# A change to a kernel

A Trainium2 kernel in Tile for eight cores. Each change is traced through the code before it is run; then its result is given, and at the end why.

## The inputs

From the reference program:

~~~python
kernel_name = 'mk_cond_seq_d1_seqx_r2_3b6518'
_drawn_inputs = setup_float32
def setup_float32(seed: int=0):
    np.random.seed(seed)
    _w = jnp.asarray
    def _rec_inputs():
        import jax
        import jax.numpy as jnp
        _rk = jax.random.key(0)
        x = -0.000125 + 0.9999 * jax.random.normal(jax.random.fold_in(_rk, 1), (4, 1024, 1024), jnp.float32)
        _lenS = 1024 - jax.random.randint(jax.random.fold_in(_rk, 7), (4,), 0, max(1, 1024 // 4) + 1, jnp.int32)
        _lenS2 = 1024 - jax.random.randint(jax.random.fold_in(_rk, 8), (4,), 0, max(1, 1024 // 4) + 1, jnp.int32)
        cond_2048 = 0.00782532 + 1.00527 * jax.random.normal(jax.random.fold_in(_rk, 11), (4, 1024), jnp.float32)
        return (x, cond_2048)
    x, cond_2048 = _rec_inputs()
    def _L0_cond_setup():
        import jax, jax.numpy as jnp
        import numpy as np
        B, T, LATENT, FFN, TEMB = (4, 2048, 128, 512, 1024)
        D = 8 * LATENT
        LN_EPS = 1e-05
        def _layernorm(h, g, b):
            mu = jnp.mean(h, axis=-1, keepdims=True)
            var = jnp.mean(jnp.square(h - mu), axis=-1, keepdims=True)
            return (h - mu) * jax.lax.rsqrt(var + LN_EPS) * g + b
        key = jax.random.key(0)
        ks = jax.random.split(key, 12)
        s1 = 1.0 / np.sqrt(LATENT)
        s2 = 1.0 / np.sqrt(FFN)
        sd = 1.0 / np.sqrt(D)
        st = 1.0 / np.sqrt(TEMB)
        return {'x': jax.random.normal(ks[0], (B, T, D), dtype=jnp.float32), 'emb': jax.random.normal(ks[1], (B, TEMB), dtype=jnp.float32), 'W1': jax.random.uniform(ks[2], (8, LATENT, FFN), jnp.float32, -s1, s1), 'b1': jax.random.uniform(ks[3], (8, FFN), jnp.float32, -s1, s1), 'W2': jax.random.uniform(ks[4], (8, FFN, LATENT), jnp.float32, -s2, s2), 'b2': jax.random.uniform(ks[5], (8, LATENT), jnp.float32, -s2, s2), 'emb_W': jax.random.uniform(ks[6], (TEMB, 2 * D), jnp.float32, -st, st), 'emb_b': jax.random.uniform(ks[7], (2 * D,), jnp.float32, -st, st), 'ln_g': jnp.ones((D,), jnp.float32), 'ln_b': jnp.zeros((D,), jnp.float32), 'out_W': jax.random.uniform(ks[8], (D, D), jnp.float32, -sd, sd), 'out_b': jax.random.uniform(ks[9], (D,), jnp.float32, -sd, sd)}
    _L0_cond_all = _L0_cond_setup()
    _L0_cond_in = {k: v for k, v in _L0_cond_all.items() if k in ('W1', 'b1', 'W2', 'b2', 'emb_W', 'emb_b', 'ln_g', 'ln_b', 'out_W', 'out_b')}
    del _L0_cond_all
    return {'x': x, 'cond_2048': cond_2048, 'L0_cond_W1': _L0_cond_in['W1'], 'L0_cond_b1': _L0_cond_in['b1'], 'L0_cond_W2': _L0_cond_in['W2'], 'L0_cond_b2': _L0_cond_in['b2'], 'L0_cond_emb_W': _L0_cond_in['emb_W'], 'L0_cond_emb_b': _L0_cond_in['emb_b'], 'L0_cond_ln_g': _L0_cond_in['ln_g'], 'L0_cond_ln_b': _L0_cond_in['ln_b'], 'L0_cond_out_W': _L0_cond_in['out_W'], 'L0_cond_out_b': _L0_cond_in['out_b']}
def setup_float32(seed=0):
    import zlib
    import numpy as np
    out = dict(_drawn_inputs(seed))
    spreads = {'L0_cond_ln_g': (1.0, 0.2), 'L0_cond_ln_b': (0.0, 0.1)}
    factors = {'L0_cond_emb_b': 6.371, 'L0_cond_out_b': 3.407}
    for name, (base, spread) in spreads.items():
        noise = np.random.default_rng([zlib.crc32(name.encode()), seed]).standard_normal(out[name].shape)
        drawn = base * np.exp(spread * noise) if base else spread * noise
        out[name] = jnp.asarray(drawn.astype(out[name].dtype))
    for name, factor in factors.items():
        out[name] = (out[name] * factor).astype(out[name].dtype)
    return out
def setup_inputs():
    return {k: jnp.asarray(v).astype(jnp.bfloat16) for k, v in setup_float32(0).items()}
~~~

## The kernel

This version passes the check below. Lines that stand in the diff are not repeated here, as marked.

~~~python
# ... lines 1 to 5 stand in the diff
    logical_to_physical_core_id,
)
BF = mybir.dt.bfloat16
F32 = mybir.dt.float32
ACT = mybir.ActivationFunctionType
# ... lines 11 to 28 stand in the diff
        tc.sbuf_pool(name="work", bufs=2) as wp,
# ... lines 30 to 254 stand in the diff
                    phys = [
                        logical_to_physical_core_id(base + s, arm.node_id_4, trn_type="TRN2")
# ... lines 257 to 338 stand in the diff
~~~

## The check

Each version is built for the chip and then run in the instruction-level simulator with its race detector on. The run must end, and the outputs must be finite and agree with the reference within bounds. A version can fail by a data race, a semaphore race, a deadlock, NaN or inf, wrong values, a read of memory that it has not written, or a refusal by the build. The simulator fills memory that was never written with NaN and refuses most reads of bytes that still belong to an earlier tile. Tile gives a tile its slot at its first write; tiles of one tag take their slots in the order in which the code first writes them, while other ready work may be reordered; a deadlock over slots is found when the kernel is built.

## Change 1, to the kernel above

~~~diff
--- before.py
+++ after.py
@@ -1,5 +1,5 @@
 import numpy as np
-from concourse import bass, mybir
+from concourse import bass, masks, mybir
 from concourse.libnrt import (
     PhysicalAddress,
     get_dma_mask_from_physical,
@@ -11,18 +11,60 @@
 ALU = mybir.AluOpType
 ET = mybir.EngineType
 ALL = ("core_a", "core_b", "hbm")
+GROUPS = [[0], [1, 2], [3]]
+DVE_BIAS = {(0, 1), (0, 3), (0, 5), (0, 7)}
+LAT = 0.25
 def input_shard_spec():
     return {
         "x": (("core_a", "core_b"), "hbm", None),
         "L0_cond_emb_W": (None, ALL),
         "L0_cond_emb_b": (ALL,),
     }
+class Plan:
+    def __init__(self, slots):
+        self.tasks = {}
+        self.slots = slots
+    def add(self, name, eng, dur, deps, prio, fn, take=None, free=None, at=0.0):
+        self.tasks[name] = dict(
+            name=name, eng=eng, dur=dur, deps=deps, prio=prio, fn=fn, take=take, free=free, at=at
+        )
+    def order(self):
+        end, free_at, out = {}, {}, []
+        released = {k: [0.0] * n for k, n in self.slots.items()}
+        todo = dict(self.tasks)
+        while todo:
+            best = None
+            for n, t in todo.items():
+                if any(d not in end for d in t["deps"]):
+                    continue
+                r = t["at"]
+                for d in t["deps"]:
+                    r = max(r, end[d] + (LAT if self.tasks[d]["eng"] != t["eng"] else 0.0))
+                if t["take"]:
+                    if not released[t["take"]]:
+                        continue
+                    r = max(r, released[t["take"]][0])
+                s = max(r, free_at.get(t["eng"], 0.0))
+                key = (round(s, 2), t["prio"], n)
+                if best is None or key < best[0]:
+                    best = (key, s, n)
+            _, s, n = best
+            t = todo.pop(n)
+            if t["take"]:
+                released[t["take"]].pop(0)
+            end[n] = s + t["dur"]
+            free_at[t["eng"]] = end[n]
+            if t["free"]:
+                released[t["free"]].append(end[n] + LAT)
+                released[t["free"]].sort()
+            out.append((s, n))
+        return [n for _, n in out], end
 def kernel(tc, ins, outs):
     nc = tc.nc
     x = ins["x"]
     out = outs[0][:, :, :].rearrange("b t d -> (b t) d").rearrange("(r t p) d -> p r t d", r=8, p=128)
     W1, W2 = ins["L0_cond_W1"], ins["L0_cond_W2"]
-    oW = ins["L0_cond_out_W"]
+    oWv = ins["L0_cond_out_W"][:, :].rearrange("(k p) n -> p k n", p=128)
     EPS = 1e-5
     with (
         tc.sbuf_pool(name="const", bufs=1) as cp,
@@ -30,225 +72,318 @@
         tc.psum_pool(name="ps", bufs=2) as ps,
     ):
         xt = [cp.tile([128, 1024], BF, name=f"xt{t}") for t in range(4)]
-        xT = [cp.tile([128, 8, 128], BF, name=f"xT{t}") for t in range(4)]
-        xTg = [cp.tile([128, 8, 256], BF, name=f"xTg{g}") for g in range(2)]
+        xTg = [cp.tile([128, 8, 128 * len(G)], BF, name=f"xTg{g}") for g, G in enumerate(GROUPS)]
         w1 = [cp.tile([128, 2, 512], BF, name=f"w1_{i}") for i in range(4)]
         w2 = [cp.tile([128, 2, 4, 128], BF, name=f"w2_{i}") for i in range(4)]
         ow = [cp.tile([128, 8, 512], BF, name=f"ow{h}") for h in range(2)]
         ew = cp.tile([128, 8, 256], BF, name="ew")
-        rows = {n: cp.tile([1, 1024], BF, name=f"row_{n}") for n in ("b2", "ob", "g", "b")}
+        b2row = cp.tile([1, 1024], BF, name="b2row")
         embb = cp.tile([1, 256], BF, name="embb")
-        cnd = cp.tile([32, 128], BF, name="cnd")
+        cgb = cp.tile([48, 128], BF, name="cgb")
         b1n = cp.tile([8, 512], BF, name="b1n")
         ident = cp.tile([128, 128], BF, name="ident")
         ones = cp.tile([1, 128], BF, name="ones")
-        halves = cp.tile([1, 128], BF, name="halves")
-        mhalf = cp.tile([128, 1], F32, name="mhalf")
-        bc = {n: cp.tile([128, 1024], BF, name=f"bc_{n}") for n in ("b2", "ob", "g", "b")}
+        b2bc = cp.tile([128, 1024], BF, name="b2bc")
+        obbc = cp.tile([128, 1024], BF, name="obbc")
         b1T = cp.tile([128, 4, 8], F32, name="b1T")
         cT = cp.tile([128, 4, 8], F32, name="cT")
         ct = cp.tile([128, 4, 8], F32, name="ct")
+        gbh = cp.tile([128, 16], F32, name="gbh")
         semb = cp.tile([128, 8, 4, 2], BF, name="semb")
         esrc = cp.tile([8, 256], BF, name="esrc")
         edst = cp.tile([1, 8, 256], BF, name="edst")
-        Abc = cp.tile([128, 1024], BF, name="Abc")
-        Cbc = cp.tile([128, 1024], BF, name="Cbc")
-        xb = [cp.tile([128, 1024], BF, name=f"xb{t}") for t in range(4)]
+        Acol = cp.tile([128, 8], F32, name="Acol")
+        Ccol = cp.tile([128, 8], F32, name="Ccol")
+        ysb = [cp.tile([128, 1024], BF, name=f"ysb{t}") for t in range(4)]
+        st = [cp.tile([128, 2, 6], F32, name=f"st{t}") for t in range(4)]
+        mv = [cp.tile([128, 2], F32, name=f"mv{t}") for t in range(4)]
+        rs = [cp.tile([128, 1], F32, name=f"rs{t}") for t in range(4)]
+        vT = [cp.tile([128, 8, 128], BF, name=f"vT{t}") for t in range(4)]
+        sT = [cp.tile([128, 8, 128], BF, name=f"sT{t}") for t in range(4)]
         osb = [[cp.tile([128, 512], BF, name=f"osb{t}_{h}") for h in range(2)] for t in range(4)]
         big = cp.tile([128, 4, 2, 8, 512], BF, name="big")
-        tid = nc.inline_tensor(np.eye(128, dtype=np.float32), name="ident_tab")
         with (
-            tc.manual_schedule(
-                engines={ET.PE, ET.Activation, ET.DVE, ET.Pool, ET.SP}
-            ),
+            tc.manual_schedule(engines={ET.PE, ET.Activation, ET.DVE, ET.Pool, ET.SP}),
             tc.collective(
-                replica_groups=[list(range(8))],
-                shared_outs=[big[:], edst[:]],
-                sems=9,
+                replica_groups=[list(range(8))], shared_outs=[big[:], edst[:]], sems=9
             ) as cc,
         ):
-            nc.gpsimd.dma_start(out=ident[:], in_=tid[:])
+            def ld_w(i):
+                nc.sync.dma_start(out=w1[i][:], in_=W1[2 * i : 2 * i + 2].rearrange("e l f -> l e f"))
+                nc.sync.dma_start(
+                    out=w2[i][:], in_=W2[2 * i : 2 * i + 2].rearrange("e (p c) l -> p e c l", c=4)
+                )
+            def ld_x(t):
+                nc.sync.dma_start(out=xt[t][:], in_=x[0, t * 128 : t * 128 + 128, :])
             nc.scalar.dma_start(
-                out=cnd[:],
-                in_=ins["cond_2048"][:, :].rearrange("b (c p) -> (b c) p", p=128),
+                out=cgb[0:32, :], in_=ins["cond_2048"][:, :].rearrange("b (c p) -> (b c) p", p=128)
             )
-            nc.scalar.dma_start(out=rows["b2"][:], in_=ins["L0_cond_b2"][:, :].flatten().unsqueeze(0))
             nc.scalar.dma_start(out=b1n[:], in_=ins["L0_cond_b1"][:, :])
-            nc.scalar.dma_start(out=embb[:], in_=ins["L0_cond_emb_b"][:].unsqueeze(0))
-            nc.sync.dma_start(out=xt[0][:], in_=x[0, 0:128, :])
-            nc.sync.dma_start(out=xt[1][:], in_=x[0, 128:256, :])
+            nc.scalar.dma_start(out=b2row[:], in_=ins["L0_cond_b2"][:, :].flatten().unsqueeze(0))
+            nc.scalar.preload_act_table(ACT.Gelu)
+            ld_x(0)
+            nc.vector.memset(ones[:], 1.0)
+            masks.make_identity(nc, ident[:])
+            ld_w(0)
+            nc.gpsimd.dma_start(
+                out=cgb[32:40, :], in_=ins["L0_cond_ln_g"][:].rearrange("(c p) -> c p", p=128)
+            )
+            nc.gpsimd.dma_start(
+                out=cgb[40:48, :], in_=ins["L0_cond_ln_b"][:].rearrange("(c p) -> c p", p=128)
+            )
+            nc.gpsimd.dma_start(out=embb[:], in_=ins["L0_cond_emb_b"][:].unsqueeze(0))
+            ld_w(1)
+            ld_x(1)
+            ld_w(2)
             nc.sync.dma_start(
                 out=ew[:], in_=ins["L0_cond_emb_W"][:, :].rearrange("(c p) n -> p c n", p=128)
             )
-            for i in range(4):
-                nc.sync.dma_start(
-                    out=w1[i][:], in_=W1[2 * i : 2 * i + 2].rearrange("e l f -> l e f")
+            ld_w(3)
+            ld_x(2)
+            ld_x(3)
+            nc.sync.dma_start(
+                out=obbc[:], in_=ins["L0_cond_out_b"][:].unsqueeze(0).broadcast_to([128, 1024])
+            )
+            P = Plan({"h": 3, "y": 2, "o": 2, "t": 1, "hT": 6})
+            add = P.add
+            xat = [3.0, 7.0, 13.0, 13.8]
+            wat = [4.6, 6.2, 8.6, 11.8]
+            tl = {}
+            def b2b(h):
+                def pe():
+                    p = tl["b2", h] = ps.tile([128, 512], F32, name="o", tag="o")
+                    nc.tensor.matmul(
+                        p[:], lhsT=ones[:], rhs=b2row[:, h * 512 : h * 512 + 512], start=True, stop=True
+                    )
+                def ev():
+                    nc.scalar.copy(b2bc[:, h * 512 : h * 512 + 512], tl["b2", h][:])
+                add(f"b2p{h}", "PE", 0.43, [], 0, pe, take="o", at=2.6)
+                add(f"b2e{h}", "ACT", 0.48, [f"b2p{h}"], 0, ev, free="o")
+            def cnd_pe():
+                p = tl["cnd"] = ps.tile([128, 80], BF, name="tp", tag="t", bufs=1)
+                nc.tensor.transpose(p[:, 0:48], cgb[:], ident[0:48, 0:48])
+                for c in range(4):
+                    nc.tensor.transpose(p[:, 48 + 8 * c : 56 + 8 * c], b1n[:, c::4], ident[0:8, 0:8])
+            def cnd_ev():
+                p = tl["cnd"]
+                nc.vector.tensor_copy(b1T[:], p[:, 48:80].rearrange("p (c e) -> p c e", c=4))
+                nc.vector.tensor_scalar(
+                    cT[:], p[:, 0:32].rearrange("p (b c) -> p b c", b=4), 0.5, None, ALU.mult
                 )
-                nc.sync.dma_start(
-                    out=w2[i][:],
-                    in_=W2[2 * i : 2 * i + 2].rearrange("e (p c) l -> p e c l", c=4),
+                nc.vector.tensor_scalar(gbh[:], p[:, 32:48], 0.5, None, ALU.mult)
+            def semb_ev():
+                for d in range(2):
+                    nc.vector.scalar_tensor_tensor(
+                        semb[:, :, :, d].rearrange("p c b -> p b c"), ct[:], 1.0, cT[:], ALU.add, ALU.mult
+                    )
+            b2b(0)
+            b2b(1)
+            add("cndp", "PE", 0.4, [], 0, cnd_pe, take="t", at=3.2)
+            add("cnde", "DVE", 0.4, ["cndp"], 0, cnd_ev, free="t")
+            add("cndt", "ACT", 0.2, ["cnde"], 0, lambda: nc.scalar.activation(ct[:], cT[:], ACT.Tanh))
+            add("semb", "DVE", 0.3, ["cndt"], 5, semb_ev)
+            def eo_pe():
+                p = tl["eo"] = ps.tile([8, 256], F32, name="o", tag="o")
+                for c in range(8):
+                    nc.tensor.matmul(
+                        p[:], lhsT=semb[:, c].rearrange("p b d -> p (b d)"), rhs=ew[:, c, :],
+                        start=(c == 0), stop=False,
+                    )
+                nc.tensor.matmul(p[:], lhsT=ones[:, 0:8], rhs=embb[:], start=False, stop=True)
+            def eo_send():
+                inc = cc.remote_dma_broadcast_einops(
+                    edst[:], esrc[:], remote_sem=cc.sems[8],
+                    rearrange="R (S p) c -> S p R c", sizes={"p": 1},
                 )
-            nc.gpsimd.dma_start(out=rows["ob"][:], in_=ins["L0_cond_out_b"][:].unsqueeze(0))
-            nc.gpsimd.dma_start(out=rows["g"][:], in_=ins["L0_cond_ln_g"][:].unsqueeze(0))
-            nc.gpsimd.dma_start(out=rows["b"][:], in_=ins["L0_cond_ln_b"][:].unsqueeze(0))
-            oWv = oW[:, :].rearrange("(k p) n -> p k n", p=128)
-            nc.sync.dma_start(out=xt[2][:], in_=x[0, 256:384, :])
-            nc.sync.dma_start(out=xt[3][:], in_=x[0, 384:512, :])
-            nc.sync.dma_start(out=ow[0][:], in_=oWv[:, :, 0:512])
-            nc.sync.dma_start(out=ow[1][:], in_=oWv[:, :, 512:1024])
-            nc.vector.memset(ones[:], 1.0)
-            nc.vector.memset(halves[:], 0.5)
-            nc.vector.memset(mhalf[:], -0.5)
-            def bcast(n):
+                cc.wait_inc(cc.sems[8], inc, acquire=[edst[:]])
                 for h in range(2):
-                    p = ps.tile([128, 512], F32, name="o", tag="o")
+                    nc.gpsimd.memset(ow[h][0:1, 0, 0:1], 0.0)
+                for h in range(2):
+                    nc.sync.dma_start(out=ow[h][:], in_=oWv[:, :, h * 512 : h * 512 + 512])
+            def col_pe():
+                p = tl["col"] = ps.tile([128, 16], F32, name="o", tag="o")
+                ef = edst[:].rearrange("p r c -> p (r c)")
+                for j in range(16):
                     nc.tensor.matmul(
-                        p[:], lhsT=ones[:], rhs=rows[n][:, h * 512 : h * 512 + 512],
+                        p[:, j : j + 1], lhsT=ef[:, j * 128 : j * 128 + 128], rhs=ones[:, 0:1],
                         start=True, stop=True,
                     )
-                    nc.scalar.copy(bc[n][:, h * 512 : h * 512 + 512], p[:])
-            pt = ps.tile([128, 64], BF, name="tp", tag="t", bufs=1)
-            nc.tensor.transpose(pt[:, 0:32], cnd[:], ident[0:32, 0:32])
-            for c in range(4):
-                nc.tensor.transpose(
-                    pt[:, 32 + 8 * c : 40 + 8 * c], b1n[:, c::4], ident[0:8, 0:8]
-                )
-            nc.vector.tensor_scalar(
-                cT[:], pt[:, 0:32].rearrange("p (b c) -> p b c", b=4), 0.5, None, ALU.mult
-            )
-            nc.vector.tensor_copy(b1T[:], pt[:, 32:64].rearrange("p (c e) -> p c e", c=4))
-            nc.scalar.activation(ct[:], cT[:], ACT.Tanh)
-            for d in range(2):
-                nc.vector.scalar_tensor_tensor(
-                    semb[:, :, :, d].rearrange("p c b -> p b c"), ct[:], 1.0, cT[:], ALU.add, ALU.mult
-                )
+            def col_ev():
+                p = tl["col"]
+                nc.vector.scalar_tensor_tensor(Acol[:], p[:, 0:8], 1.0, gbh[:, 0:8], ALU.add, ALU.mult)
+                nc.vector.scalar_tensor_tensor(Ccol[:], p[:, 0:8], 1.0, gbh[:, 8:16], ALU.add, ALU.mult)
+                nc.vector.scalar_tensor_tensor(Ccol[:], p[:, 8:16], 0.5, Ccol[:], ALU.mult, ALU.add)
+            add("eop", "PE", 1.2, ["semb"], -5, eo_pe, take="o", at=9.9)
+            add("eoe", "DVE", 0.33, ["eop"], -5, lambda: nc.vector.tensor_copy(esrc[:], tl["eo"][:]), free="o")
+            add("eos", "Pool", 1.4, ["eoe"], -5, eo_send)
+            add("colp", "PE", 0.8, ["eos"], -5, col_pe, take="o", at=14.8)
+            add("cole", "DVE", 0.5, ["colp"], -5, col_ev, free="o")
+            tile_g = {t: (g, j) for g, G in enumerate(GROUPS) for j, t in enumerate(G)}
             def xpose(t):
-                p = ps.tile([128, 8, 128], BF, name="tp", tag="t", bufs=1)
-                for e in range(8):
-                    nc.tensor.transpose(p[:, e, :], xt[t][:, e * 128 : e * 128 + 128], ident[:])
-                dst = xTg[t // 2][:, :, (t % 2) * 128 : (t % 2) * 128 + 128]
-                if t % 2 == 0:
-                    nc.vector.tensor_copy(dst, p[:])
-                else:
-                    nc.scalar.copy(dst, p[:])
-            bcast("b2")
-            xpose(0)
-            xpose(1)
-            pe = ps.tile([8, 256], F32, name="o", tag="o")
-            for c in range(8):
-                nc.tensor.matmul(
-                    pe[:], lhsT=semb[:, c].rearrange("p b d -> p (b d)"), rhs=ew[:, c, :],
-                    start=(c == 0), stop=False,
-                )
-            nc.tensor.matmul(pe[:], lhsT=ones[:, 0:8], rhs=embb[:], start=False, stop=True)
-            nc.vector.tensor_copy(esrc[:], pe[:])
-            inc = cc.remote_dma_broadcast_einops(
-                edst[:], esrc[:], remote_sem=cc.sems[8],
-                rearrange="R (S p) c -> S p R c", sizes={"p": 1},
-            )
-            cc.wait_inc(cc.sems[8], inc, acquire=[edst[:]])
-            hT = {}
-            yps = {}
-            ysb = {}
-            st = {}
-            def F(g, e):
-                h = wp.tile([128, 4, 256], BF, name="hT", tag="hT", bufs=4)
-                hT[g, e] = h
-                for c2 in range(2):
-                    p = ps.tile([128, 2, 256], F32, name="h", tag="h", bufs=3)
-                    for k in range(2):
-                        c = c2 * 2 + k
-                        nc.tensor.matmul(
-                            p[:, k, :], lhsT=w1[e // 2][:, e % 2, c::4], rhs=xTg[g][:, e, :],
-                            start=True, stop=True,
+                g, j = tile_g[t]
+                def pe():
+                    p = tl["x", t] = ps.tile([128, 8, 128], BF, name="tp", tag="t", bufs=1)
+                    for e in range(8):
+                        nc.tensor.transpose(p[:, e, :], xt[t][:, e * 128 : e * 128 + 128], ident[:])
+                def ev():
+                    nc.vector.tensor_copy(xTg[g][:, :, j * 128 : j * 128 + 128], tl["x", t][:])
+                add(f"xp{t}", "PE", 0.55, [], 10 * g - 1, pe, take="t", at=xat[t])
+                add(f"xe{t}", "DVE", 0.6, [f"xp{t}"], 0, ev, free="t")
+                def xb():
+                    nc.gpsimd.tensor_tensor(xt[t][:], xt[t][:], obbc[:], ALU.add)
+                add(f"xb{t}", "Pool", 2.07, [f"xp{t}"], t, xb, at=15.0)
+            def ffn(g, e):
+                G = GROUPS[g]
+                W = 128 * len(G)
+                xe = [f"xe{t}" for t in G]
+                pr = 10 * g + e
+                per = 512 // W
+                hs = []
+                def m1(q):
+                    def f():
+                        if q == 0:
+                            tl["hT", g, e] = wp.tile([128, 4, W], BF, name=f"hT{W}", tag="hT", bufs=6)
+                        p = tl["h", g, e, q] = ps.tile([128, per, W], F32, name="h", tag="h", bufs=3)
+                        for k in range(per):
+                            nc.tensor.matmul(
+                                p[:, k, :], lhsT=w1[e // 2][:, e % 2, q * per + k :: 4], rhs=xTg[g][:, e, :],
+                                start=True, stop=True,
+                            )
+                    return f
+                def ge(q):
+                    def f():
+                        p, h = tl["h", g, e, q], tl["hT", g, e]
+                        for k in range(per):
+                            c = q * per + k
+                            nc.scalar.activation(h[:, c, :], p[:, k, :], ACT.Gelu, bias=b1T[:, c, e : e + 1])
+                    return f
+                def bi(q):
+                    def f():
+                        p, h = tl["h", g, e, q], tl["hT", g, e]
+                        for k in range(per):
+                            c = q * per + k
+                            nc.vector.tensor_scalar(
+                                h[:, c, :], p[:, k, :], b1T[:, c, e : e + 1], None, ALU.add
+                            )
+                    return f
+                def ge2():
+                    h = tl["hT", g, e]
+                    nc.scalar.activation(h[:], h[:], ACT.Gelu)
+                nq = 4 // per
+                if nq == 1:
+                    add(f"hal{g}{e}", "X", 0.0, [], pr, lambda: None, take="hT")
+                for q in range(nq):
+                    dep = xe + (["cnde"] if q == 0 else [f"m1{g}{e}{q-1}"])
+                    if nq > 1 and q == 0:
+                        add(f"hal{g}{e}", "X", 0.0, [], pr, lambda: None, take="hT")
+                    dep = dep + [f"hal{g}{e}"]
+                    add(f"m1{g}{e}{q}", "PE", 0.27, dep, pr, m1(q), take="h", at=wat[e // 2] - 0.8)
+                    if (g, e) in DVE_BIAS:
+                        add(f"bi{g}{e}{q}", "DVE", per * (0.06 + W / 960), [f"m1{g}{e}{q}"], pr, bi(q), free="h")
+                    else:
+                        add(f"ge{g}{e}{q}", "ACT", per * (0.144 + W / 1200), [f"m1{g}{e}{q}"], pr, ge(q), free="h")
+                        hs.append(f"ge{g}{e}{q}")
+                if (g, e) in DVE_BIAS:
+                    add(f"ge{g}{e}", "ACT", 0.05 + 4 * W / 1200, [f"bi{g}{e}{q}" for q in range(nq)], pr, ge2)
+                    hs.append(f"ge{g}{e}")
+                hf, qq = e // 4, e % 4
+                for j, t in enumerate(G):
+                    def m2(j=j, t=t):
+                        h = tl["hT", g, e]
+                        if qq == 0:
+                            tl["y", t, hf] = ps.tile([128, 512], F32, name="y", tag="y", bufs=2)
+                        y = tl["y", t, hf]
+                        for c in range(4):
+                            nc.tensor.matmul(
+                                y[:, qq * 128 : qq * 128 + 128],
+                                lhsT=h[:, c, j * 128 : j * 128 + 128],
+                                rhs=w2[e // 2][:, e % 2, c, :],
+                                start=(c == 0), stop=(c == 3),
+                            )
+                    deps = hs + ([f"m2{g}{e-1}{t}"] if e else []) + ([f"m2{g}{e}{G[0]}"] if j else [])
+                    add(
+                        f"m2{g}{e}{t}", "PE", 0.27, deps, pr - 0.5, m2,
+                        take="y" if qq == 0 else None,
+                        free="hT" if j == len(G) - 1 else None, at=wat[e // 2],
+                    )
+                    if qq == 3:
+                        def ye(t=t):
+                            y = ysb[t][:, hf * 512 : hf * 512 + 512]
+                            nc.vector.tensor_tensor(
+                                y, tl["y", t, hf][:], b2bc[:, hf * 512 : hf * 512 + 512], ALU.add
+                            )
+                        def ys(t=t):
+                            nc.vector.bn_stats(st[t][:, hf, :], ysb[t][:, hf * 512 : hf * 512 + 512])
+                        add(f"ye{t}{hf}", "DVE", 0.63, [f"m2{g}{e}{t}", "b2e1"], -2, ye, free="y")
+                        add(f"ys{t}{hf}", "DVE", 0.63, [f"ye{t}{hf}"], -1, ys)
+            def post(t):
+                def la():
+                    nc.vector.bn_aggr(mv[t][:], st[t][:].rearrange("p a b -> p (a b)"))
+                def lp():
+                    nc.gpsimd.tensor_scalar(rs[t][:], mv[t][:, 1:2], EPS, -0.5, ALU.add, ALU.pow)
+                def lz():
+                    nc.vector.tensor_scalar(
+                        ysb[t][:], ysb[t][:], mv[t][:, 0:1], rs[t][:], ALU.subtract, ALU.mult
+                    )
+                def tp():
+                    p = tl["z", t] = ps.tile([128, 8, 128], BF, name="tp", tag="t", bufs=1)
+                    for e in range(8):
+                        nc.tensor.transpose(p[:, e, :], ysb[t][:, e * 128 : e * 128 + 128], ident[:])
+                def v(h):
+                    def f():
+                        for k in range(h * 4, h * 4 + 4):
+                            nc.vector.tensor_scalar(
+                                vT[t][:, k, :], tl["z", t][:, k, :], Acol[:, k : k + 1], Ccol[:, k : k + 1],
+                                ALU.mult, ALU.add,
+                            )
+                    return f
+                def th(h):
+                    ks = slice(h * 4, h * 4 + 4)
+                    return lambda: nc.scalar.activation(sT[t][:, ks, :], vT[t][:, ks, :], ACT.Tanh)
+                def s(h):
+                    ks = slice(h * 4, h * 4 + 4)
+                    return lambda: nc.vector.scalar_tensor_tensor(
+                        sT[t][:, ks, :], sT[t][:, ks, :], 1.0, vT[t][:, ks, :], ALU.add, ALU.mult
+                    )
+                def o(h, a):
+                    def f():
+                        if a == 0:
+                            tl["o", t, h] = ps.tile([128, 512], F32, name="o", tag="o")
+                        p = tl["o", t, h]
+                        for k in range(a * 4, a * 4 + 4):
+                            nc.tensor.matmul(
+                                p[:], lhsT=sT[t][:, k, :], rhs=ow[h][:, k, :], start=(k == 0), stop=(k == 7)
+                            )
+                    return f
+                def oe(h):
+                    return lambda: nc.vector.tensor_tensor(
+                        osb[t][h][:], tl["o", t, h][:], xt[t][:, h * 512 : h * 512 + 512], ALU.add
+                    )
+                add(f"la{t}", "DVE", 0.3, [f"ys{t}0", f"ys{t}1"], -2, la)
+                add(f"lp{t}", "Pool", 0.6, [f"la{t}"], -9, lp)
+                add(f"lz{t}", "DVE", 0.46, [f"lp{t}"], -3, lz)
+                add(f"tp{t}", "PE", 0.55, [f"lz{t}"], -5, tp, take="t")
+                for h in range(2):
+                    add(f"v{t}{h}", "DVE", 0.78, [f"tp{t}", "cole"], -3, v(h), free="t" if h else None)
+                    add(f"th{t}{h}", "ACT", 0.48, [f"v{t}{h}"], -5, th(h))
+                    add(f"s{t}{h}", "DVE", 0.6, [f"th{t}{h}"], -4, s(h))
+                for h in range(2):
+                    for a in range(2):
+                        deps = [f"s{t}0", f"s{t}1"] + ([f"o{t}{h}0"] if a else []) + ([f"o{t}01"] if h else [])
+                        if t:
+                            deps.append(f"o{t-1}11")
+                        add(
+                            f"o{t}{h}{a}", "PE", 1.05, deps, 100 + 10 * t + h, o(h, a),
+                            take="o" if a == 0 else None, at=18.5 if h == 0 else 21.5,
                         )
-                    for k in range(2):
-                        c = c2 * 2 + k
-                        nc.scalar.activation(
-                            h[:, c, :], p[:, k, :], ACT.Gelu, bias=b1T[:, c, e : e + 1]
-                        )
-            def S(g, e):
-                h = hT.pop((g, e))
-                hf, q = e // 4, e % 4
-                for t in range(2):
-                    if q == 0:
-                        yps[g, t] = ps.tile([128, 512], F32, name="y", tag="y", bufs=2)
-                    for c in range(4):
-                        nc.tensor.matmul(
-                            yps[g, t][:, q * 128 : q * 128 + 128],
-                            lhsT=h[:, c, t * 128 : t * 128 + 128],
-                            rhs=w2[e // 2][:, e % 2, c, :],
-                            start=(c == 0), stop=(c == 3),
-                        )
-                if q == 3:
-                    for t in range(2):
-                        if hf == 0:
-                            ysb[g, t] = wp.tile([128, 1024], BF, name="ysb", tag="ysb", bufs=4)
-                            st[g, t] = wp.tile([128, 2, 6], F32, name="st", tag="st", bufs=4)
-                        y = ysb[g, t][:, hf * 512 : hf * 512 + 512]
-                        nc.vector.tensor_tensor(
-                            y, yps[g, t][:], bc["b2"][:, hf * 512 : hf * 512 + 512], ALU.add
-                        )
-                        nc.vector.bn_stats(st[g, t][:, hf, :], y)
-            vv = {}
-            def LN(g):
-                mv = wp.tile([128, 2, 2], F32, name="mv", tag="mv")
-                rs = wp.tile([128, 2], F32, name="rs", tag="rs")
-                for t in range(2):
-                    nc.vector.bn_aggr(mv[:, t, :], st[g, t][:].rearrange("p a b -> p (a b)"))
-                nc.vector.tensor_scalar(rs[:], mv[:, :, 1], EPS, None, ALU.add)
-                for t in range(2):
-                    nc.gpsimd.tensor_tensor(rs[:, t : t + 1], rs[:, t : t + 1], mhalf[:], ALU.pow)
-                for t in range(2):
-                    v = wp.tile([128, 1024], BF, name="v", tag="v", bufs=4)
-                    vv[g, t] = v
-                    nc.vector.tensor_scalar(
-                        v[:], ysb[g, t][:], mv[:, t, 0:1], rs[:, t : t + 1], ALU.subtract, ALU.mult
-                    )
-                    nc.vector.tensor_tensor(v[:], v[:], Abc[:], ALU.mult)
-                    nc.vector.tensor_tensor(v[:], v[:], Cbc[:], ALU.add)
-            sT = {}
-            def T(g, t):
-                p = ps.tile([128, 8, 128], BF, name="tp", tag="t", bufs=1)
-                for e in range(8):
-                    nc.tensor.transpose(p[:, e, :], vv[g, t][:, e * 128 : e * 128 + 128], ident[:])
-                th = wp.tile([128, 8, 128], BF, name="th", tag="th")
-                nc.scalar.activation(th[:], p[:], ACT.Tanh)
-                s = wp.tile([128, 8, 128], BF, name="sT", tag="sT", bufs=3)
-                sT[g, t] = s
-                nc.vector.scalar_tensor_tensor(s[:], th[:], 1.0, p[:], ALU.add, ALU.mult)
-            def O(g, t, h):
-                p = ps.tile([128, 512], F32, name="o", tag="o")
-                for k in range(8):
-                    nc.tensor.matmul(
-                        p[:], lhsT=sT[g, t][:, k, :], rhs=ow[h][:, k, :],
-                        start=(k == 0), stop=(k == 7),
-                    )
-                tt = g * 2 + t
-                nc.vector.tensor_tensor(
-                    osb[tt][h][:], p[:], xb[tt][:, h * 512 : h * 512 + 512], ALU.add
-                )
-            def XB(t):
-                nc.gpsimd.tensor_tensor(xb[t][:], xt[t][:], bc["ob"][:], ALU.add)
-            def COND():
-                ef = edst[:].rearrange("p r c -> p (r c)")
-                for h in range(2):
-                    hs = slice(h * 512, h * 512 + 512)
-                    p = ps.tile([128, 512], F32, name="o", tag="o")
-                    nc.tensor.matmul(p[:], lhsT=halves[:], rhs=ef[:, hs], start=True, stop=True)
-                    nc.vector.scalar_tensor_tensor(
-                        Abc[:, hs], p[:], 0.5, bc["g"][:, hs], ALU.add, ALU.mult
-                    )
-                    nc.vector.scalar_tensor_tensor(
-                        Cbc[:, hs], p[:], 0.5, bc["b"][:, hs], ALU.add, ALU.mult
-                    )
-                    p2 = ps.tile([128, 512], F32, name="o", tag="o")
-                    nc.tensor.matmul(
-                        p2[:], lhsT=halves[:], rhs=ef[:, 1024 + h * 512 : 1536 + h * 512],
-                        start=True, stop=True,
-                    )
-                    nc.vector.tensor_tensor(Cbc[:, hs], p2[:], Cbc[:, hs], ALU.add)
-            def SEND(t):
+                    add(f"oe{t}{h}", "DVE", 0.63, [f"o{t}{h}1", f"xb{t}"], 0, oe(h), free="o")
+                    deps = [f"oe{t}{h}"]
+                    if (t, h) != (0, 0):
+                        deps.append(f"sd{t}{0}" if h else f"sd{t-1}{1}")
+                    add(f"sd{t}{h}", "Pool", 0.4, deps, 0, lambda h=h: send(t, h))
+            def send(t, h):
+                hs = slice(h * 512, h * 512 + 512)
+                sem = cc.sems[t * 2 + h]
                 for arm in tc.SwitchCoreId([ET.Pool, ET.SP], n=128):
                     rank = arm.logical % 8
                     base = arm.logical - rank
@@ -257,82 +392,29 @@
                         for s in range(8)
                     ]
                     if rank == 0:
-                        if t == 0:
+                        if (t, h) == (0, 0):
                             cc.wait_entry_barrier(synchronizes=[])
                         got = sum(
                             bin(get_dma_mask_from_physical(phys[s], phys[0])).count("1")
                             for s in range(1, 8)
                         )
-                        for h in range(2):
-                            hs = slice(h * 512, h * 512 + 512)
-                            cc.wait_inc(
-                                cc.sems[t * 2 + h], got, acquire=[big[:, t, h, 1:8, :]]
-                            )
-                            nc.sync.dma_start(out=out[:, 0, t, hs], in_=osb[t][h][:])
-                            nc.sync.dma_start(out=out[:, 1:8, t, hs], in_=big[:, t, h, 1:8, :])
+                        cc.wait_inc(sem, got, acquire=[big[:, t, h, 1:8, :]])
+                        nc.sync.dma_start(out=out[:, 0, t, hs], in_=osb[t][h][:])
+                        nc.sync.dma_start(out=out[:, 1:8, t, hs], in_=big[:, t, h, 1:8, :])
                     else:
                         pa = PhysicalAddress.from_phys(phys[0], node_id=arm.node_id_4)
-                        for h in range(2):
-                            cc.remote_dma(
-                                big[:, t, h, rank, :],
-                                osb[t][h][:],
-                                remote_sem=cc.sems[t * 2 + h],
-                                pid=pa.pnc,
-                                routing_id=pa.rid,
-                                dma_engine_mask=get_dma_mask_from_physical(phys[rank], phys[0]),
-                            )
-            F(0, 0)
-            F(0, 1)
-            for e in range(1, 7):
-                S(0, e - 1)
-                F(0, e + 1)
-                if e == 1:
-                    bcast("g")
-                if e == 2:
-                    bcast("b")
-                if e == 3:
-                    bcast("ob")
-                    XB(0)
-                if e == 5:
-                    xpose(2)
-                    XB(1)
-            S(0, 6)
-            xpose(3)
-            F(1, 0)
-            S(0, 7)
-            COND()
-            LN(0)
-            F(1, 1)
-            S(1, 0)
-            F(1, 2)
-            S(1, 1)
-            F(1, 3)
-            S(1, 2)
-            F(1, 4)
-            S(1, 3)
-            T(0, 0)
-            F(1, 5)
-            S(1, 4)
-            T(0, 1)
-            XB(2)
-            XB(3)
-            O(0, 0, 0)
-            F(1, 6)
-            S(1, 5)
-            O(0, 0, 1)
-            SEND(0)
-            F(1, 7)
-            S(1, 6)
-            S(1, 7)
-            O(0, 1, 0)
-            LN(1)
-            O(0, 1, 1)
-            SEND(1)
-            T(1, 0)
-            T(1, 1)
-            O(1, 0, 0)
-            O(1, 0, 1)
-            SEND(2)
-            O(1, 1, 0)
-            O(1, 1, 1)
-            SEND(3)
+                        cc.remote_dma(
+                            big[:, t, h, rank, :], osb[t][h][:], remote_sem=sem, pid=pa.pnc,
+                            routing_id=pa.rid,
+                            dma_engine_mask=get_dma_mask_from_physical(phys[rank], phys[0]),
+                        )
+            for t in range(4):
+                xpose(t)
+            for g in range(len(GROUPS)):
+                for e in range(8):
+                    ffn(g, e)
+            for t in range(4):
+                post(t)
+            names, end = P.order()
+            for n in names:
+                P.tasks[n]["fn"]()
~~~

### Trace

1. The hunks in order.
   - Imports gain `masks`. `GROUPS`, `DVE_BIAS`, `LAT` and class `Plan` are new, and `Plan` orders tasks at build time.
   - Buffers: `xTg` is three tiles, `cgb` [48,128] merges cond, g and b, and `Acol`/`Ccol`/`gbh` replace the row broadcasts. `ysb`, `st`, `mv`, `rs`, `vT` and `sT` become per-tile constants.
   - Loads: the identity is made on chip, `obbc` is loaded by a broadcast DMA, and `ow` is loaded inside `eo_send`.
   - Tasks: `b2b`, `cnd`, `eo`, `col`, `xpose`, `ffn`, `post` and `send`, using PSUM tags t(1), o(2), h(3), y(2) and SBUF tag hT(6).
   - `send` works per (t, h) on `cc.sems[t * 2 + h]`. `xb` is now added in place into `xt`.

2. Space. PSUM tags need 1+2+3+2 = 8 banks. `[128, per, W]` F32 is 4·128·4 = 2048 bytes or 2·256·4 = 2048 bytes, and `[128,8,128]` BF is 2048 bytes, so each tile is one bank. In SBUF, `big` is 64 KiB, `ow` 16, the two weight sets 16, `xt` and `xTg` 16, `ysb`/`vT`/`sT`/`osb` 32, and hT 6·2 = 12. With `edst`, `ew` and the small tiles the total is about 175 KiB. The Trainium skill's SBUF page gives about 208 usable, so it fits.

3. Does emission order ever put a consumer before its producer? `order()` admits a task only if every dep is in `end`, and a `take` only if `released` is non-empty. A release is appended only when its freeing task has been emitted. Hence every queue wait from a dep or a slot points to something earlier in one global order, which rules out a local cycle.

4. Can `best` stay None? Follow the hT slots: `hal` tasks have no deps and priority 10g+e. At time 0, hal00 to hal05 take the six slots, and later ones follow in (g, e) order. For y, the last group's hal20 needs eleven earlier hT tiles freed, 8 from group 0 and (1,0) to (1,2). By then both t1 and t2 have begun their first half. If t3 takes a y slot while t1 waits for its second half, t2's e=3 needs only t1's e=3, which is done, so a slot comes free. The remaining group 1 tiles are already allocated. The plan progresses to the end.

5. Tag t has one slot. xp0 (at 3.0, priority -1) goes before cndp, xe0 frees it, and then cndp takes it. `tp0` may hold it while `v00` waits for `cole`, but `cole` depends on `colp`, `eos`, `eop`, `semb` and `cnde`, none of which needs t after `cnde`. The `v{t}1` task frees t. `v{t}0` has the same deps and a smaller name, so it is emitted first. Both reads precede reuse.

6. Undeclared dependencies. `ye{t}0` names only `b2e1` but reads the half written by `b2e0`. With b2p0 at 2.6 to 3.03, b2e0 is ready at 3.28. b2p1 runs after xp0, from about 3.58, so b2e1 is ready after 4. b2e0 is emitted first and that read is ordered. `ow` is read by `o`, whose chain s, th, v, cole, colp, eos puts the DMA emission earlier. `ones`, `ident` and `b1n` are written before the plan runs.

7. Condition transpose. `cgb` receives rows 0:32, 32:40 and 40:48, all 48 written. The outputs are 0:48, then 48+8c to 56+8c for c = 0..3, ending at 80. Every run has an even length, as the PSUM page wants for 2-byte transposes. cT reads 0:32, gbh reads 32:48, b1T reads 48:80. The names match the bytes.

8. Column modulation. `ef[:, j * 128 : j * 128 + 128]` times `ones[:, 0:1]` puts emb[j·128+p] on partition p, column j. Sixteen starts share one bank. Each clears bits, not data, and no group accumulates afterwards, so all columns survive. Old: A = (0.5·scale+0.5)·g. New: (scale+1)·0.5g, equal. C = (scale+1)·0.5b + 0.5·shift, equal as well. In `v`, block k after the transpose holds feature k·128+p, matching `Acol[:, k : k + 1]`. Then `sT = (tanh v + 1)·v` is SiLU of 2v, as before.

9. FFN, first trip (0,0): W=128, per=4, one h tile; columns c::4 for c=0..3 match `b1n[:, c::4]` and w2's `(p c)`. For (1,3): W=256, per=2, and q=1 covers c=2 and 3. Last, (2,7): hf=1, qq=3, frees y through `ye31`. For (0,1) DVE adds the bias into bf16 h and `ge2` applies Gelu in place. This rounds the preactivation of four experts for one tile only, an error near 2^-9, small beside the existing bf16 chain. All `bi` precede `ge01`, and m2 waits on `hs`, which contains it.

10. Is the in-place `xb` a hazard? It overwrites `xt[t]`, which the PE transposes read. Its dep `xp{t}` puts those reads earlier in emission, so tracking orders the write behind them. `oe` names `xb{t}` before reading the sum. GpSimd touches only SBUF here. `lp` is also SBUF only, with mv and rs written and read through tracked tiles. `pow` already ran on that engine, though as tensor_tensor; whether the tensor_scalar form is accepted the Trainium skill does not say.

11. `eo_send`: `nc.gpsimd.memset(ow[h][0:1, 0, 0:1], 0.0)` writes one element, then the DMA covers all of `ow[h]`. The write-after-write is tracked, so the load merely starts after the memset. `cc.wait_inc(cc.sems[8], inc, acquire=[edst[:]])` precedes `colp` in emission and acquires edst.

12. Sends. `sd` tasks chain (0,0), (0,1), … (3,1), with the entry barrier once at (0,0). Each has its own semaphore 0 to 7, and 8 belongs to edst, so no wait can be met by another send's increments. Rank 0's Pool may stall inside `sd00`, delaying its own later `lp` or `xb`. The other ranks need nothing from it after the broadcast, so they still send.

13. Operands: every DVE op has at most one PSUM tensor, the two pointer scalars in `v` and `lz` are both F32, and `th` and `s` work on bf16 views. In-place `lz` reads `mv` and `rs` made before it.

14. Weighing: order, slots, algebra and shapes close. The riskiest new access is `ye{t}0` reading `b2bc` with only `b2e1` declared, closed by the key `(round(s, 2), t["prio"], n)` that emits b2e0 earlier. What remains is acceptance of unseen helpers. The forecast is a pass.

Verdict before the run: it passes the check (chance of passing: 80 in 100).

### Result

The version was refused by the build.

~~~text
AssertionError: tensor_scalar on nc.gpsimd: op0=add and op1=pow must each be one of bypass, add, subtract, mult, max, min, is_equal, is_gt, is_ge, is_le, is_lt, the Pool engine's TENSOR_SCALAR op set (neuron-cc: NCC_IXCG966 "Instruction engine check failed (Pool)"; a bit-vector op pair is a Vector-engine-only form there, NCC_IBIR766). not_equal and the bit-vector ops run on nc.vector.tensor_scalar; divide, pow, mod and abs_max on neither engine's tensor_scalar
~~~

## Trying a fix

The message rejects a `tensor_scalar` on `nc.gpsimd` whose op0 is add and whose op1 is pow: pow is outside the Pool engine's set, and on neither engine's `tensor_scalar`. The one such line is in `lp`, where change 1 fused `EPS` and the power -0.5 into `nc.gpsimd.tensor_scalar(rs[t][:], ...)`. The removed `LN` used two instructions: a VectorE `tensor_scalar` with add alone, then `nc.gpsimd.tensor_tensor` with pow against the tile `mhalf` of -0.5. Step 10 left this form open. A repair has to supply (var + EPS)^-0.5 in accepted forms; if it takes the removed `tensor_tensor` form, `mhalf` comes back too. Moving the fused line to VectorE would meet the same refusal. The add fits in `la`, which already writes `mv[t]` there, and pow stays in `lp`. No other printed `tensor_scalar` uses pow.

~~~diff
--- before.py
+++ after.py
@@ -84,4 +84,5 @@
         ident = cp.tile([128, 128], BF, name="ident")
         ones = cp.tile([1, 128], BF, name="ones")
+        mhalf = cp.tile([128, 1], F32, name="mhalf")
         b2bc = cp.tile([128, 1024], BF, name="b2bc")
         obbc = cp.tile([128, 1024], BF, name="obbc")
@@ -124,4 +125,5 @@
             ld_x(0)
             nc.vector.memset(ones[:], 1.0)
+            nc.vector.memset(mhalf[:], -0.5)
             masks.make_identity(nc, ident[:])
             ld_w(0)
@@ -320,6 +322,7 @@
                 def la():
                     nc.vector.bn_aggr(mv[t][:], st[t][:].rearrange("p a b -> p (a b)"))
+                    nc.vector.tensor_scalar(rs[t][:], mv[t][:, 1:2], EPS, None, ALU.add)
                 def lp():
-                    nc.gpsimd.tensor_scalar(rs[t][:], mv[t][:, 1:2], EPS, -0.5, ALU.add, ALU.pow)
+                    nc.gpsimd.tensor_tensor(rs[t][:], rs[t][:], mhalf[:], ALU.pow)
                 def lz():
                     nc.vector.tensor_scalar(
~~~

Both replacement forms ran in the kernel before the change, and `lp` depends on `la`, so `rs[t]` holds var + EPS before pow reads it and `lz` reads it. `mhalf` adds 32 bytes per partition, padding included, to about 175 KiB. The plan's tasks and durations stay as they are, and the refusal came while a task's `fn` ran, so `order()` had already returned. The remaining risk is a fault hidden behind the refusal, in slots, sends or the simulated run; a pass is more likely. Chance of passing: 80 in 100.

The patched version passed the check.

The run confirms that the split forms build and that the whole version ends within the bounds; it was not run on a chip. The four edits were tested only together. The patch cures the fault: no `tensor_scalar` carries `pow`, and `(var + EPS)^-0.5` is computed as before. It gives up the single fused instruction in `lp`, adding a VectorE add per tile and the constant `mhalf`.

## Why change 1 failed

The deciding rule comes from the message: each ALU op of a `tensor_scalar` on `nc.gpsimd` must belong to the set accepted there for that form, whatever the same engine accepts in another form. Before the change, `LN(g)` kept to it: VectorE did the add in its own `tensor_scalar`, and `pow` ran in a Pool `tensor_tensor` whose exponent came from a tile.

On a chip. The build refuses this version, so no program exists and nothing reaches a chip.

The trace in hindsight. Step 10 reached the deciding line and let it go: "`pow` already ran on that engine, though as tensor_tensor". It saw that the instruction form differed and moved on with the question open. Step 13 then checked operands of the DVE and activation ops and no ALU op of a Pool instruction, and step 14 reduced the question to "acceptance of unseen helpers", though the call is printed in full. The diff itself gave the warning: the passing `LN(g)` used a DVE add, a separate Pool `tensor_tensor` and a tile `mhalf` whose sole use was as exponent, an odd expense if an immediate exponent were accepted. The patched version goes back to those forms inside the new tasks and passes.

Step 12 has a false statement too: "Rank 0's Pool may stall inside `sd00`, delaying its own later `lp` or `xb`", if the wait for the peers' data is meant. `cc.wait_inc` by default only declares the count and holds no engine; the later DMA that reads `big`, issued from `nc.sync`, waits.

To carry over. When a change fuses or re-forms an instruction, check each ALU op against what that engine accepts for that instruction form; `pow` passing in a Pool `tensor_tensor` shows nothing about a Pool `tensor_scalar`.
